# Full macaron layer (FFN, ALiBi attention, FFN) as one raw five-engine program: weight dequantisation, split-precision matmuls, shared SBUF regions and hand-written semaphores

A Trainium2 kernel in raw Bass, reviewed for correctness before it was run.

## The reference

~~~python
import numpy as np
import jax
import jax.numpy as jnp
def _softmax(x, axis=-1):
    return jax.nn.softmax(x, axis=axis)
def _gelu(x):
    return jax.nn.gelu(x, approximate=True)
def _silu(x):
    return jax.nn.silu(x)
def _sigmoid(x):
    return jax.nn.sigmoid(x)
def _layernorm(x, axis=-1, eps=1e-05):
    m = jnp.mean(x, axis=axis, keepdims=True)
    v = jnp.var(x, axis=axis, keepdims=True)
    return (x - m) / jnp.sqrt(v + eps)
def _scatter_add(tgt, idx, src, axis=0):
    return tgt.at[idx].add(src)
def _segment_sum(src, seg, n):
    return jax.ops.segment_sum(src, seg, n)
kernel_name = 'mk_macaron_d1_jaxref_r8_6ebb4d'
def setup_inputs(seed: int=0):
    np.random.seed(seed)
    _w = jnp.asarray
    def _L0_attn_setup():
        import jax, jax.numpy as jnp
        import numpy as np
        D_MODEL = 256
        N_HEADS = 16
        SEQ_LEN = 256
        BATCH = 2
        BIAS_MAX = 8.0
        def alibi_bias(n_heads, seq_len, dtype):
            pos = jnp.arange(1 - seq_len, 1, dtype=dtype)
            m = jnp.arange(1, n_heads + 1, dtype=dtype) * (BIAS_MAX / n_heads)
            slopes = 1.0 / 2.0 ** m
            return pos[None, :] * slopes[:, None]
        key = jax.random.key(seed)
        k1, k2, k3 = jax.random.split(key, 3)
        s = 1.0 / np.sqrt(D_MODEL)
        x = jax.random.normal(k1, (BATCH, SEQ_LEN, D_MODEL), dtype=jnp.float32)
        Wqkv = jax.random.normal(k2, (3 * D_MODEL, D_MODEL), dtype=jnp.float32) * s
        b_qkv = jnp.zeros((3 * D_MODEL,), dtype=jnp.float32)
        Wout = jax.random.normal(k3, (D_MODEL, D_MODEL), dtype=jnp.float32) * s
        b_out = jnp.zeros((D_MODEL,), dtype=jnp.float32)
        return {'x': x, 'Wqkv': Wqkv, 'b_qkv': b_qkv, 'Wout': Wout, 'b_out': b_out}
    _L0_attn_in = _L0_attn_setup()
    def _L0_ffn_setup():
        import jax, jax.numpy as jnp
        import numpy as np
        BLOCK_SIZE = 32
        HIDDEN_SIZE = 256
        MLP_DIM = 2048
        NVFP4_LUT = jnp.array([0.0, 0.5, 1.0, 1.5, 2.0, 3.0, 4.0, 6.0, 0.0, -0.5, -1.0, -1.5, -2.0, -3.0, -4.0, -6.0], dtype=jnp.float32)
        def dequant_nvfp4(W_packed, scales, block=BLOCK_SIZE):
            N = W_packed.shape[0]
            low = W_packed & 15
            high = W_packed >> 4 & 15
            idx = jnp.stack([low, high], axis=-1).reshape(N, -1)
            vals = NVFP4_LUT[idx]
            K = vals.shape[1]
            vals = vals.reshape(N, K // block, block) * scales[:, :, None]
            return vals.reshape(N, K)
        key = jax.random.key(seed)
        ks = jax.random.split(key, 7)
        x = jax.random.normal(ks[0], (4, 32, HIDDEN_SIZE), dtype=jnp.float32)
        gate_W_packed = jax.random.randint(ks[1], (MLP_DIM, HIDDEN_SIZE // 2), 0, 32, dtype=jnp.int32)
        gate_scales = jax.random.uniform(ks[2], (MLP_DIM, HIDDEN_SIZE // BLOCK_SIZE), dtype=jnp.float32) * 0.1 + 0.001
        up_W_packed = jax.random.randint(ks[3], (MLP_DIM, HIDDEN_SIZE // 2), 0, 32, dtype=jnp.int32)
        up_scales = jax.random.uniform(ks[4], (MLP_DIM, HIDDEN_SIZE // BLOCK_SIZE), dtype=jnp.float32) * 0.1 + 0.001
        down_W_packed = jax.random.randint(ks[5], (HIDDEN_SIZE, MLP_DIM // 2), 0, 32, dtype=jnp.int32)
        down_scales = jax.random.uniform(ks[6], (HIDDEN_SIZE, MLP_DIM // BLOCK_SIZE), dtype=jnp.float32) * 0.1 + 0.001
        return {'x': x, 'gate_W_packed': gate_W_packed, 'gate_scales': gate_scales, 'up_W_packed': up_W_packed, 'up_scales': up_scales, 'down_W_packed': down_W_packed, 'down_scales': down_scales}
    _L0_ffn_in = _L0_ffn_setup()
    _d = {'L0_attn_x': _L0_attn_in['x'], 'L0_attn_Wqkv': _L0_attn_in['Wqkv'], 'L0_attn_b_qkv': _L0_attn_in['b_qkv'], 'L0_attn_Wout': _L0_attn_in['Wout'], 'L0_attn_b_out': _L0_attn_in['b_out'], 'L0_ffn_gate_W_packed': _L0_ffn_in['gate_W_packed'], 'L0_ffn_gate_scales': _L0_ffn_in['gate_scales'], 'L0_ffn_up_W_packed': _L0_ffn_in['up_W_packed'], 'L0_ffn_up_scales': _L0_ffn_in['up_scales'], 'L0_ffn_down_W_packed': _L0_ffn_in['down_W_packed'], 'L0_ffn_down_scales': _L0_ffn_in['down_scales']}
    _x0 = _d['L0_attn_x']
    _d['L0_attn_x'] = jax.random.normal(jax.random.fold_in(jax.random.key(seed), 1), (8, 256, 256), dtype=_x0.dtype)
    del _x0
    return _d
def reference(L0_attn_x, L0_attn_Wqkv, L0_attn_b_qkv, L0_attn_Wout, L0_attn_b_out, L0_ffn_gate_W_packed, L0_ffn_gate_scales, L0_ffn_up_W_packed, L0_ffn_up_scales, L0_ffn_down_W_packed, L0_ffn_down_scales):
    def _L0_attn_ref(x, Wqkv, b_qkv, Wout, b_out):
        import jax, jax.numpy as jnp
        import numpy as np
        D_MODEL = 256
        N_HEADS = 16
        SEQ_LEN = 256
        BATCH = 2
        BIAS_MAX = 8.0
        def alibi_bias(n_heads, seq_len, dtype):
            pos = jnp.arange(1 - seq_len, 1, dtype=dtype)
            m = jnp.arange(1, n_heads + 1, dtype=dtype) * (BIAS_MAX / n_heads)
            slopes = 1.0 / 2.0 ** m
            return pos[None, :] * slopes[:, None]
        B, S, D = x.shape
        H = N_HEADS
        hd = D // H
        scale = 1.0 / jnp.sqrt(jnp.asarray(hd, dtype=x.dtype))
        qkv = x @ Wqkv.T + b_qkv
        q, k, v = jnp.split(qkv, 3, axis=-1)
        q = q.reshape(B, S, H, hd)
        k = k.reshape(B, S, H, hd)
        v = v.reshape(B, S, H, hd)
        scores = jnp.einsum('bqhd,bkhd->bhqk', q, k) * scale
        bias = alibi_bias(H, S, x.dtype)
        scores = scores + bias[None, :, None, :]
        causal = jnp.tril(jnp.ones((S, S), dtype=bool))
        scores = jnp.where(causal[None, None, :, :], scores, jnp.asarray(-1000000000.0, dtype=x.dtype))
        p = jax.nn.softmax(scores, axis=-1)
        ctx = jnp.einsum('bhqk,bkhd->bqhd', p, v).reshape(B, S, D)
        return ctx @ Wout.T + b_out
    def _L0_ffn_ref(x, gate_W_packed, gate_scales, up_W_packed, up_scales, down_W_packed, down_scales):
        import jax, jax.numpy as jnp
        import numpy as np
        BLOCK_SIZE = 32
        HIDDEN_SIZE = 256
        MLP_DIM = 2048
        NVFP4_LUT = jnp.array([0.0, 0.5, 1.0, 1.5, 2.0, 3.0, 4.0, 6.0, 0.0, -0.5, -1.0, -1.5, -2.0, -3.0, -4.0, -6.0], dtype=jnp.float32)
        def dequant_nvfp4(W_packed, scales, block=BLOCK_SIZE):
            N = W_packed.shape[0]
            low = W_packed & 15
            high = W_packed >> 4 & 15
            idx = jnp.stack([low, high], axis=-1).reshape(N, -1)
            vals = NVFP4_LUT[idx]
            K = vals.shape[1]
            vals = vals.reshape(N, K // block, block) * scales[:, :, None]
            return vals.reshape(N, K)
        B, S, H = x.shape
        xt = x.reshape(B * S, H)
        Wg = dequant_nvfp4(gate_W_packed, gate_scales)
        Wu = dequant_nvfp4(up_W_packed, up_scales)
        Wd = dequant_nvfp4(down_W_packed, down_scales)
        gate = jnp.einsum('th,nh->tn', xt, Wg)
        up = jnp.einsum('th,nh->tn', xt, Wu)
        gelu = jnp.tanh(0.7978845608028654 * (gate + 0.044715 * gate ** 3)) * gate * 0.5 + gate * 0.5
        inter = gelu * up
        out = jnp.einsum('tn,hn->th', inter, Wd)
        return out.reshape(B, S, H)
    x = L0_attn_x
    x = x + 0.5 * _L0_ffn_ref(_layernorm(x, axis=-1), L0_ffn_gate_W_packed, L0_ffn_gate_scales, L0_ffn_up_W_packed, L0_ffn_up_scales, L0_ffn_down_W_packed, L0_ffn_down_scales)
    x = x + _L0_attn_ref(_layernorm(x, axis=-1), L0_attn_Wqkv, L0_attn_b_qkv, L0_attn_Wout, L0_attn_b_out)
    x = x + 0.5 * _L0_ffn_ref(_layernorm(x, axis=-1), L0_ffn_gate_W_packed, L0_ffn_gate_scales, L0_ffn_up_W_packed, L0_ffn_up_scales, L0_ffn_down_W_packed, L0_ffn_down_scales)
    return x
_drawn_inputs = setup_inputs
def setup_inputs(seed=0):
    import zlib
    import numpy as np
    out = dict(_drawn_inputs(seed))
    spreads = {'L0_attn_b_qkv': (0.0, 0.49), 'L0_attn_b_out': (0.0, 0.492)}
    factors = {}
    for name, (base, spread) in spreads.items():
        noise = np.random.default_rng([zlib.crc32(name.encode()), seed]).standard_normal(out[name].shape)
        drawn = base * np.exp(spread * noise) if base else spread * noise
        out[name] = jnp.asarray(drawn.astype(out[name].dtype))
    for name, factor in factors.items():
        out[name] = (out[name] * factor).astype(out[name].dtype)
    return out
~~~

## The kernel

A first version; none has passed the check yet.

The kernel keeps X and all dequantised weights resident in SBUF and runs half-FFN, causal ALiBi attention and half-FFN over four 512-token tiles. Operands are split into float32r high and low parts so that fast matmuls keep near-fp32 accuracy. Attention stacks the parts of Q and K, the ALiBi bias and the negated row maximum as extra contraction rows, and a ones column in `Vx` yields the softmax denominator. Phase-local buffers share one SBUF region, and every engine is ordered by counting semaphores inside hardware loops.

~~~python
from contextlib import ExitStack
import numpy as np
import concourse.bass as bass
from concourse import mybir
F32, F32R, F16, BF16, I32 = (mybir.dt.float32, mybir.dt.float32r, mybir.dt.float16,
                             mybir.dt.bfloat16, mybir.dt.int32)
ALU = mybir.AluOpType
ACT = mybir.ActivationFunctionType
AX = mybir.AxisListType
P = 128
D = 256
KT = D // P
MLP = 2048
NT = MLP // P
B, S = 8, 256
TILE = 512
TILES = B * S // TILE
SUB = TILE // P
H, HD = 16, 16
PAIRS = H // 2
HALF = PAIRS // 2
CH = 512
CHUNKS = MLP // CH
NCH = CH // P
EPS = 1e-5
EXP_SHIFT = 15 * float(np.log(2.0))
MASKED = -1e30
VP = 3 * HD + 1
VW = 64
def macaron_kernel(nc, x, gate_pk, gate_sc, up_pk, up_sc, down_pk, down_sc, wqkv, bqk, bv, wout, bout, aux, out):
    ctx = ExitStack()
    with ctx:
        cursor = [nc.sbuf_base]
        def place(name, shape, dt, at=None):
            size = int(np.prod(shape[1:])) * (2 if dt in (F16, BF16) else 4)
            if at is None:
                at = (cursor[0] + 31) // 32 * 32
                cursor[0] = at + size
            return nc.alloc_sbuf_tensor_at(name, shape, dt, offset=at), at + size
        def sb(name, shape, dt):
            return place(name, shape, dt)[0]
        def sem(name):
            return ctx.enter_context(nc.semaphore(name))
        WG = sb("WG", [P, 2, KT, MLP], F32R)
        WU = sb("WU", [P, 2, KT, MLP], F32R)
        WD = sb("WD", [P, NT, 2, D], F32R)
        WQ = sb("WQ", [P, 2, KT, 3 * D], F32R)
        WO = sb("WO", [P, 2, KT, D], F32R)
        X = sb("X", [P, TILES * SUB, D], F32)
        yT = sb("yT", [P, 2, KT, TILE], F32R)
        yn = sb("yn", [P, SUB, D], F32)
        ident = sb("ident", [P, P], F32)
        identb = sb("identb", [P, P], BF16)
        mask = sb("mask", [P, 2, P], BF16)
        maskT = sb("maskT", [P, 2, P], BF16)
        bqk_sb = sb("bqk_sb", [P, 4], F32)
        bqk_s = sb("bqk_s", [P, 4], F32)
        bv_sb = sb("bv_sb", [P, D], F32)
        bo_sb = sb("bo_sb", [P, D], F32)
        st6 = sb("st6", [P, SUB, 6], F32)
        mv = sb("mv", [P, SUB, 2], F32)
        ve = sb("ve", [P, SUB], F32)
        rstd = sb("rstd", [P, SUB], F32)
        mhalf = sb("mhalf", [P, SUB], F32)
        shift = sb("shift", [P, 1], F32)
        mx = sb("mx", [P, 2, 2, 2, HALF], F32)
        NM = sb("NM", [P, 2, 2, 2, 2, HALF], F32)
        rc = sb("rc", [P, 2, 8], F32)
        region = (cursor[0] + 31) // 32 * 32
        QS, e = place("QS", [P, PAIRS, S], F32R, region)
        KS, region2 = place("KS", [P, PAIRS, S], F32R, e)
        pk, e = place("pk", [P, 2, CH], I32, region)
        sc, e = place("sc", [P, 2, CH], F32, e)
        dT, e = place("dT", [P, 2, CH], I32, e)
        dU, e = place("dU", [P, 2, CH], I32, e)
        assert e <= region2
        ih, e = place("ih", [P, 3, TILE], F32R, region2)
        il, e = place("il", [P, 3, TILE], F32R, e)
        gb, e = place("gb", [P, 2, TILE], F32, e)
        tb, e = place("tb", [P, 2, TILE], F32, e)
        wf, e = place("wf", [P, 2, CH], F32, e)
        wqs, e = place("wqs", [P, KT, 3 * D], F32, e)
        wos, e = place("wos", [P, KT, D], F32, e)
        end_a = e
        HL, e = place("HL", [P, 4, 2, S], F32R, region2)
        v32, e = place("v32", [P, 2, D], F32, e)
        vr, e = place("vr", [P, 2, D], F32, e)
        Vx, e = place("Vx", [P, 2, H, VW], BF16, e)
        Pf, e = place("Pf", [P, 2, 2, 384], F32, e)
        Ph, e = place("Ph", [P, 2, 2, 384], F16, e)
        Pl, e = place("Pl", [P, 2, 2, 384], F16, e)
        cs, e = place("cs", [P, 2, 8, HD], F32, e)
        cx, e = place("cx", [P, 2, D], F32, e)
        CT, e = place("CT", [P, 2, KT, S], F32R, e)
        MT, e = place("MT", [16, 2, S], F32R, e)
        auxs, _ = place("auxs", [16, PAIRS, S], F32, region2)
        auxr, _ = place("auxr", [16, PAIRS, S], F32R, region2 + PAIRS * S * 4)
        assert max(e, end_a) <= nc.sbuf_usable_end, (e, end_a, nc.sbuf_usable_end)
        ps = ctx.enter_context(nc.psum_tensor("ps", [P, 8, 512], F32))
        x_first = sem("x_first")
        x_rest = sem("x_rest")
        pk_in = [sem(f"pk_in{b}") for b in range(2)]
        sc_in = [sem(f"sc_in{b}") for b in range(2)]
        wa_in = sem("wa_in")
        aux_in = sem("aux_in")
        const_done = sem("const_done")
        const_init = sem("const_init")
        vx_ones = sem("vx_ones")
        dec1 = sem("dec1")
        dec2 = sem("dec2")
        w_f = sem("w_f")
        w_hi = sem("w_hi")
        w_lo = sem("w_lo")
        wa_hi = sem("wa_hi")
        wa_lo = sem("wa_lo")
        bn1 = sem("bn1")
        bn2 = sem("bn2")
        ve_done = sem("ve_done")
        rstd_done = sem("rstd_done")
        yn_done = sem("yn_done")
        xt_done = sem("xt_done")
        yh_done = sem("yh_done")
        yl_done = sem("yl_done")
        g_ready = sem("g_ready")
        u_ready = sem("u_ready")
        gelu_done = sem("gelu_done")
        inter_done = sem("inter_done")
        hi_done = sem("hi_done")
        lo_done = sem("lo_done")
        d_done = sem("d_done")
        xa_done = sem("xa_done")
        x_done = sem("x_done")
        aux_r = sem("aux_r")
        aux_st = sem("aux_st")
        qk_ready = sem("qk_ready")
        qk_hi = sem("qk_hi")
        qk_lo = sem("qk_lo")
        v_ready = sem("v_ready")
        v_sum = sem("v_sum")
        v_1 = sem("v_1")
        v_r = sem("v_r")
        v_2 = sem("v_2")
        v_3 = sem("v_3")
        stk = sem("stk")
        s_ready = sem("s_ready")
        mx_done = sem("mx_done")
        nm_done = sem("nm_done")
        mt_ready = sem("mt_ready")
        mt_copied = sem("mt_copied")
        m_rows = sem("m_rows")
        st_ready = sem("st_ready")
        exp_done = sem("exp_done")
        pl_done = sem("pl_done")
        pv_done = sem("pv_done")
        red_done = sem("red_done")
        rc_done = sem("rc_done")
        cx_done = sem("cx_done")
        ct_ready = sem("ct_ready")
        ct_hi = sem("ct_hi")
        ct_lo = sem("ct_lo")
        o_ready = sem("o_ready")
        xb_done = sem("xb_done")
        ax_done = sem("ax_done")
        stored = sem("stored")
        ROUNDS = [(w, c) for c in range(CHUNKS) for w in range(3)]
        def codes(w, c):
            return (gate_pk, up_pk, down_pk)[w][:, c * CH:(c + 1) * CH]
        def scales(w, c):
            return (gate_sc, up_sc, down_sc)[w][:, c * CH:(c + 1) * CH]
        def weights(w, c, par, part):
            if w < 2:
                return (WG, WU)[w][:, part, par, c * CH:(c + 1) * CH]
            return WD[:, 2 * (2 * c) + par:2 * (2 * c + 1) + par + 1:2, part, :]
        def split2(ap, w):
            return ap if w < 2 else ap.rearrange("p (j h) -> p j h", j=2)
        block = ctx.enter_context(nc.Block())
        @block.sync
        def _(sp):
            xv = x.rearrange("b (s p) d -> p (b s) d", p=P)
            ov = out.rearrange("b (s p) d -> p (b s) d", p=P)
            for r, (w, c) in enumerate(ROUNDS):
                if r >= 2:
                    sp.wait_ge(dec1, 2 * (r - 1))
                sp.dma_start(pk[:, r % 2, :], codes(w, c)).then_inc(pk_in[r % 2], 16)
                if r >= 2:
                    sp.wait_ge(w_f, 2 * (r - 1))
                sp.dma_start(sc[:, r % 2, :], scales(w, c)).then_inc(sc_in[r % 2], 16)
                if r == 0:
                    sp.dma_start(X[:, 0:SUB, :], xv[:, 0:SUB, :]).then_inc(x_first, 16)
                if r == 1:
                    sp.dma_start(X[:, SUB:, :], xv[:, SUB:, :]).then_inc(x_rest, 16)
            sp.dma_start(wqs[:], wqkv).then_inc(wa_in, 16)
            sp.dma_start(wos[:], wout).then_inc(wa_in, 16)
            sp.dma_start(bqk_sb[:], bqk).then_inc(wa_in, 16)
            sp.dma_start(bv_sb[:], bv.partition_broadcast(P)).then_inc(wa_in, 16)
            sp.dma_start(bo_sb[:], bout.partition_broadcast(P)).then_inc(wa_in, 16)
            sp.wait_ge(x_done, TILES)
            sp.dma_start(auxs[:], aux).then_inc(aux_in, 16)
            sp.wait_ge(aux_r, 1)
            for a in range(2):
                sp.dma_start(KS[64 * a + 48:64 * a + 52, :, :].bitcast(F32), auxr[4 * a:4 * a + 4, :, :].bitcast(F32)).then_inc(aux_st, 16)
                sp.dma_start(QS[64 * a + 48:64 * a + 50, :, :].bitcast(F32), auxr[8 + 2 * a:10 + 2 * a, :, :].bitcast(F32)).then_inc(aux_st, 16)
            def stack_rows(c):
                sp.wait_ge(st_ready, 8 * c)
                sp.wait_ge(qk_hi, 4 * c + 4)
                sp.wait_ge(qk_lo, 4 * c + 4)
                for t, dst in ((0, QS), (1, KS)):
                    for g, part in enumerate(((0, 0, 1), (0, 1, 0))[t]):
                        for a in range(2):
                            row = 64 * a + 16 * g
                            sp.dma_start(dst[row:row + HD, :, :].bitcast(F32),
                                         HL[:, 2 * t + a, part, :].bitcast(F32)).then_inc(stk, 16)
            def max_rows(c, hf):
                sp.wait_ge(mt_copied, 2 * c + hf + 1)
                for a in range(2):
                    for part in range(2):
                        r = 8 * a + 4 * part
                        sp.dma_start(QS[64 * a + 50 + part:64 * a + 51 + part, HALF * hf:HALF * hf + HALF, :].bitcast(F32),
                                     MT[r:r + 4, hf, :].bitcast(F32)).then_inc(m_rows, 16)
            with sp.Fori(0, TILES) as i:
                for b in range(2):
                    stack_rows(2 * i + b)
                    max_rows(2 * i + b, 0)
                    max_rows(2 * i + b, 1)
            with sp.Fori(0, TILES) as i:
                first = sp.snap(SUB * i)
                sp.wait_ge(x_done, TILES + 1 + i)
                sp.dma_start(ov[:, bass.ds(first, SUB), :], X[:, bass.ds(first, SUB), :]).then_inc(stored, 16)
            sp.wait_ge(stored, 16 * TILES)
        @block.gpsimd
        def _(pool):
            for t, v in ((ident, 0.0), (identb, 0.0), (mask, 0.0), (maskT, 0.0), (mhalf, -0.5), (shift, EXP_SHIFT)):
                pool.memset(t[:], v).then_inc(const_init, 1)
            pool.wait_ge(const_init, 6)
            for t in (ident, identb):
                pool.affine_select(out=t[:, :], in_=t[:, :], compare_op=ALU.not_equal, fill=1.0, base=0,
                                   pattern=[[-1, P]], channel_multiplier=1).then_inc(const_done, 1)
            pool.affine_select(out=mask[:], in_=mask[:], compare_op=ALU.is_ge, fill=MASKED, base=0,
                               pattern=[[0, 2], [-1, P]], channel_multiplier=1).then_inc(const_done, 1)
            pool.affine_select(out=maskT[:], in_=maskT[:], compare_op=ALU.is_ge, fill=MASKED, base=0,
                               pattern=[[0, 2], [1, P]], channel_multiplier=-1).then_inc(const_done, 1)
            def inv_std(k):
                n = pool.snap(SUB * (k + 1))
                pool.wait_ge(const_init, 6)
                pool.wait_ge(bn2, n)
                pool.tensor_scalar(ve[:, :], mv[:, :, 1], EPS, None, ALU.add).then_inc(ve_done, 1)
                pool.wait_ge(ve_done, k + 1)
                pool.tensor_tensor(rstd[:, :], ve[:, :], mhalf[:, :], ALU.pow).then_inc(rstd_done, 1)
            def w_low(r):
                w, c = ROUNDS[r]
                for par in range(2):
                    k = 2 * r + par
                    pool.wait_ge(w_hi, k + 1)
                    pool.tensor_tensor(weights(w, c, par, 1), split2(wf[:, par, :], w),
                                       weights(w, c, par, 0).bitcast(F32), ALU.subtract).then_inc(w_lo, 1)
            inv_std(0)
            for r in range(len(ROUNDS)):
                w_low(r)
                if r == 5:
                    inv_std(1)
            with pool.Fori(0, TILES - 1) as i:
                inv_std(2 + i)
            pool.wait_ge(x_done, TILES)
            pool.memset(Vx[:, :, :, 3 * HD], 1.0).then_inc(vx_ones, 1)
            with pool.Fori(0, TILES) as i:
                inv_std(TILES + 1 + i)
                for b in range(2):
                    c = 2 * i + b
                    pool.wait_ge(v_1, c + 1)
                    pool.tensor_tensor(vr[:], v32[:], Vx[:, :, :, 0:HD], ALU.subtract).then_inc(v_r, 1)
                    pool.wait_ge(v_2, c + 1)
                    pool.tensor_tensor(Vx[:, :, :, 2 * HD:3 * HD], vr[:], Vx[:, :, :, HD:2 * HD],
                                       ALU.subtract).then_inc(v_3, 1)
            with pool.Fori(0, TILES) as i:
                inv_std(2 * TILES + 1 + i)
        @block.scalar
        def _(act):
            def y_high(k, bank):
                act.wait_ge(xt_done, k + 1)
                for kt in range(KT):
                    act.activation(yT[:, 0, kt, :], ps[:, bank[kt], :], ACT.Copy).then_inc(yh_done, 1)
            def w_high(r):
                w, c = ROUNDS[r]
                for par in range(2):
                    k = 2 * r + par
                    act.wait_ge(w_f, k + 1)
                    act.activation(weights(w, c, par, 0), split2(wf[:, par, :], w), ACT.Copy).then_inc(w_hi, 1)
            def ffn_tile(t, k, first=False):
                for n in range(NT):
                    act.wait_ge(g_ready, NT * t + n + 1)
                    if n >= 2 or not first:
                        act.wait_ge(inter_done, NT * t + n - 1)
                    act.activation(gb[:, n % 2, :], ps[:, 4 + n % 2, :], ACT.Gelu_apprx_tanh).then_inc(gelu_done, 1)
                    act.wait_ge(inter_done, NT * t + n + 1)
                    if n == 0 and not first:
                        act.wait_ge(d_done, NT * t)
                    if n >= 3:
                        act.wait_ge(d_done, NT * t + n - 2)
                    act.activation(ih[:, n % 3, :], tb[:, n % 2, :], ACT.Copy).then_inc(hi_done, 1)
                    if first and n % NCH == 0 and n // NCH + 1 < CHUNKS:
                        for w in range(3):
                            w_high(3 * (n // NCH + 1) + w)
                y_high(k + 1, (4, 6))
            y_high(0, (4, 6))
            for w in range(3):
                w_high(w)
            ffn_tile(0, 0, first=True)
            act.wait_ge(wa_in, 80)
            act.activation(WQ[:, 0, :, 0:D], wqs[:, :, 0:D], ACT.Copy, scale=0.25).then_inc(wa_hi, 1)
            act.activation(WQ[:, 0, :, D:3 * D], wqs[:, :, D:3 * D], ACT.Copy).then_inc(wa_hi, 1)
            act.activation(WO[:, 0, :, :], wos[:], ACT.Copy).then_inc(wa_hi, 1)
            with act.Fori(0, TILES - 1) as i:
                ffn_tile(1 + i, 1 + i)
            act.wait_ge(aux_in, 16)
            act.activation(auxr[:], auxs[:], ACT.Copy).then_inc(aux_r, 1)
            def qk_high(c):
                act.wait_ge(stk, 192 * c)
                for b in range(4):
                    act.wait_ge(qk_ready, 4 * c + b + 1)
                    act.activation(HL[:, b, 0, :], ps[:, 6 + b // 2, S * (b % 2):S * (b % 2) + S], ACT.Identity,
                                   bias=bqk_s[:, b:b + 1]).then_inc(qk_hi, 1)
            def v_parts(c):
                act.wait_ge(pv_done, 8 * c)
                act.wait_ge(v_sum, c + 1)
                act.activation(Vx[:, :, :, 0:HD], v32[:].rearrange("p t (h d) -> p t h d", h=H),
                               ACT.Copy).then_inc(v_1, 1)
                act.wait_ge(v_r, c + 1)
                act.activation(Vx[:, :, :, HD:2 * HD], vr[:].rearrange("p t (h d) -> p t h d", h=H),
                               ACT.Copy).then_inc(v_2, 1)
            def max_copy(c, hf):
                act.wait_ge(mt_ready, 2 * c + hf + 1)
                act.wait_ge(m_rows, 128 * c)
                act.activation(MT[:, hf, :], ps[0:16, 7, 0:S], ACT.Copy).then_inc(mt_copied, 1)
            def exps(c, p):
                act.wait_ge(st_ready, 8 * c + p + 1)
                u = p % 2
                if p >= 2:
                    act.wait_ge(pv_done, 8 * c + p - 1)
                act.activation(Ph[:, u], ps[:, 2:4, 0:384], ACT.Exp, bias=shift[:, 0:1]).then_inc(exp_done, 1)
                if p >= 2:
                    act.wait_ge(pl_done, 8 * c + p - 1)
                act.activation(Pf[:, u], ps[:, 2:4, 0:384], ACT.Exp, bias=shift[:, 0:1]).then_inc(exp_done, 1)
            with act.Fori(0, TILES) as i:
                for b in range(2):
                    c = 2 * i + b
                    qk_high(c)
                    v_parts(c)
                    if b == 1:
                        y_high(TILES + 1 + i, (6, 7))
                    max_copy(c, 0)
                    max_copy(c, 1)
                    for p in range(PAIRS):
                        exps(c, p)
                    act.wait_ge(ct_ready, c + 1)
                    act.activation(CT[:, 0], ps[:, 6, :].rearrange("p (k t) -> p k t", k=KT),
                                   ACT.Copy).then_inc(ct_hi, 1)
            with act.Fori(0, TILES) as i:
                ffn_tile(TILES + i, 2 * TILES + i)
        @block.vector
        def _(dve):
            def stats(k, tile):
                for s in range(SUB):
                    dve.bn_stats(st6[:, s, :], X[:, bass.ds(SUB * tile + s, 1), :].rearrange("p s d -> p (s d)")).then_inc(bn1, 1)
                n = dve.snap(SUB * (k + 1))
                dve.wait_ge(x_rest if not (isinstance(k, int) and k == 0) else x_first, 16)
                dve.wait_ge(bn1, n)
                for s in range(SUB):
                    dve.bn_aggr(mv[:, s, :], st6[:, s, :]).then_inc(bn2, 1)
            def normalise(k, tile):
                dve.wait_ge(rstd_done, k + 1)
                if not (isinstance(k, int) and k == 0):
                    dve.wait_ge(xt_done, k)
                for s in range(SUB):
                    dve.tensor_scalar(yn[:, s, :], X[:, bass.ds(SUB * tile + s, 1), :].rearrange("p s d -> p (s d)"),
                                      mv[:, s, 0:1], rstd[:, s:s + 1], ALU.subtract, ALU.mult).then_inc(yn_done, 1)
            def y_low(k, bank):
                for kt in range(KT):
                    dve.wait_ge(yh_done, KT * k + kt + 1)
                    dve.tensor_tensor(yT[:, 1, kt, :], ps[:, bank[kt], :], yT[:, 0, kt, :].bitcast(F32),
                                      ALU.subtract).then_inc(yl_done, 1)
            def dequant(r):
                w, c = ROUNDS[r]
                u = r % 2
                dve.wait_ge(pk_in[u], 16 * (r // 2 + 1))
                for par in range(2):
                    dve.tensor_scalar(dT[:, par, :], pk[:, u, :], 28 - 4 * par, 19, ALU.logical_shift_left,
                                      ALU.arith_shift_right).then_inc(dec1, 1)
                for par in range(2):
                    dve.wait_ge(dec1, 2 * r + par + 1)
                    dve.tensor_scalar(dU[:, par, :], dT[:, par, :], 0x8E00, None, ALU.bitwise_and).then_inc(dec2, 1)
                dve.wait_ge(sc_in[u], 16 * (r // 2 + 1))
                for par in range(2):
                    dve.wait_ge(dec2, 2 * r + par + 1)
                    if r >= 1:
                        dve.wait_ge(w_lo, 2 * (r - 1) + par + 1)
                    dve.scalar_tensor_tensor(out=wf[:, par, :], in0=dU[:, par, :].bitcast(F16)[:, 0::2],
                                             scalar=float(2 ** 14), in1=sc[:, u, :], op0=ALU.mult,
                                             op1=ALU.mult).then_inc(w_f, 1)
            def ffn_tile(t, k, tile, nxt, first=False):
                for n in range(NT):
                    dve.wait_ge(u_ready, NT * t + n + 1)
                    dve.wait_ge(gelu_done, NT * t + n + 1)
                    if n >= 2 or not first:
                        dve.wait_ge(hi_done, NT * t + n - 1)
                        dve.wait_ge(lo_done, NT * t + n - 1)
                    dve.tensor_tensor(tb[:, n % 2, :], ps[:, 6 + n % 2, :], gb[:, n % 2, :],
                                      ALU.mult).then_inc(inter_done, 1)
                    dve.wait_ge(hi_done, NT * t + n + 1)
                    dve.tensor_tensor(il[:, n % 3, :], tb[:, n % 2, :], ih[:, n % 3, :].bitcast(F32),
                                      ALU.subtract).then_inc(lo_done, 1)
                    if n == 4:
                        stats(k + 1, nxt)
                    if n == 7:
                        normalise(k + 1, nxt)
                    if first and n % NCH == 0 and n // NCH + 1 < CHUNKS:
                        for w in range(3):
                            dequant(3 * (n // NCH + 1) + w)
                y_low(k + 1, (4, 6))
                dve.wait_ge(d_done, NT * (t + 1))
                xt = X[:, bass.ts(tile, SUB), :]
                dve.scalar_tensor_tensor(out=xt, in0=ps[:, 0:4, 0:D], scalar=0.5, in1=xt, op0=ALU.mult,
                                         op1=ALU.add).then_inc(xa_done, 1)
                dve.wait_ge(xa_done, t + 1)
                dve.scalar_tensor_tensor(out=xt, in0=ps[:, 0:4, D:2 * D], scalar=0.5, in1=xt, op0=ALU.mult,
                                         op1=ALU.add).then_inc(x_done, 1)
            dve.wait_ge(x_first, 16)
            stats(0, 0)
            dequant(0)
            normalise(0, 0)
            dequant(1)
            y_low(0, (4, 6))
            dequant(2)
            dve.wait_ge(x_rest, 16)
            ffn_tile(0, 0, 0, 1, first=True)
            dve.wait_ge(wa_in, 80)
            dve.wait_ge(wa_hi, 3)
            dve.scalar_tensor_tensor(out=WQ[:, 1, :, 0:D], in0=wqs[:, :, 0:D], scalar=0.25,
                                     in1=WQ[:, 0, :, 0:D].bitcast(F32), op0=ALU.mult, op1=ALU.subtract).then_inc(wa_lo, 1)
            dve.tensor_tensor(WQ[:, 1, :, D:3 * D], wqs[:, :, D:3 * D], WQ[:, 0, :, D:3 * D].bitcast(F32),
                              ALU.subtract).then_inc(wa_lo, 1)
            dve.tensor_tensor(WO[:, 1], wos[:], WO[:, 0].bitcast(F32), ALU.subtract).then_inc(wa_lo, 1)
            dve.tensor_scalar(bqk_s[:, 0:2], bqk_sb[:, 0:2], 0.25, None, ALU.mult).then_inc(wa_lo, 1)
            dve.tensor_copy(bqk_s[:, 2:4], bqk_sb[:, 2:4]).then_inc(wa_lo, 1)
            with dve.Fori(0, TILES - 1) as i:
                ffn_tile(1 + i, 1 + i, 1 + i, (i + 2) & (TILES - 1))
            def qk_low(c):
                for b in range(4):
                    dve.wait_ge(qk_hi, 4 * c + b + 1)
                    dve.scalar_tensor_tensor(out=HL[:, b, 1, :], in0=ps[:, 6 + b // 2, S * (b % 2):S * (b % 2) + S],
                                             scalar=bqk_s[:, b:b + 1], in1=HL[:, b, 0, :].bitcast(F32),
                                             op0=ALU.add, op1=ALU.subtract).then_inc(qk_lo, 1)
            def v_add(c):
                dve.wait_ge(v_ready, c + 1)
                dve.wait_ge(v_3, c)
                dve.tensor_tensor(v32[:], ps[:, 6, :].rearrange("p (t d) -> p t d", t=2),
                                  bv_sb[:].unsqueeze(1).to_broadcast([P, 2, D]), ALU.add).then_inc(v_sum, 1)
            def maxima(c, p):
                hf, pp = p // HALF, p % HALF
                dve.wait_ge(s_ready, 8 * c + p + 1)
                dve.tensor_reduce(mx[:, hf, 1, :, pp], ps[:, 0:2, 0:256], AX.X, ALU.max)
                dve.tensor_reduce(mx[:, hf, 0, :, pp], ps[:, 0:2, 256:384], AX.X, ALU.max).then_inc(mx_done, 1)
            def neg_max(c, hf):
                k = 2 * c + hf
                dve.wait_ge(mx_done, 4 * k + 4)
                dve.wait_ge(mt_ready, k)
                m = mx[:, hf]
                nh, nl = NM[:, hf, :, :, 0, :], NM[:, hf, :, :, 1, :]
                dve.tensor_scalar(nh.bitcast(F32R), m, -1.0, None, ALU.mult).then_inc(nm_done, 1)
                dve.wait_ge(nm_done, 2 * k + 1)
                dve.scalar_tensor_tensor(out=nl.bitcast(F32R), in0=m, scalar=-1.0, in1=nh, op0=ALU.mult,
                                         op1=ALU.subtract).then_inc(nm_done, 1)
            def p_low(c, p):
                u = p % 2
                dve.wait_ge(exp_done, 16 * c + 2 * p + 2)
                if p >= 2:
                    dve.wait_ge(pv_done, 8 * c + p - 1)
                dve.tensor_tensor(Pl[:, u], Pf[:, u], Ph[:, u], ALU.subtract).then_inc(pl_done, 1)
            def context(c, hf):
                k = 2 * c + hf
                dve.wait_ge(pv_done, 4 * k + 4)
                dve.wait_ge(cx_done, k)
                for qt in range(2):
                    o = ps[:, 4 + qt, 0:8 * VP].rearrange("p (h v) -> p h v", v=VP)
                    dve.tensor_reduce(cs[:, qt], o[:, :, 0:3 * HD].rearrange("p h (t d) -> p h d t", t=3),
                                      AX.X, ALU.add).then_inc(red_done, 1)
                o = ps[:, 4:6, 0:8 * VP].rearrange("p q (h v) -> p q h v", v=VP)
                dve.reciprocal(rc[:], o[:, :, :, 3 * HD]).then_inc(rc_done, 1)
                dve.wait_ge(red_done, 2 * k + 2)
                dve.wait_ge(rc_done, k + 1)
                dve.wait_ge(ct_ready, c)
                dve.tensor_tensor(cx[:, :, P * hf:P * hf + P].rearrange("p q (h d) -> p q h d", h=8), cs[:],
                                  rc[:].unsqueeze(3).to_broadcast([P, 2, 8, HD]), ALU.mult).then_inc(cx_done, 1)
            def finish(c):
                dve.wait_ge(ct_hi, c + 1)
                dve.tensor_tensor(CT[:, 1], ps[:, 6, :].rearrange("p (k t) -> p k t", k=KT),
                                  CT[:, 0].bitcast(F32), ALU.subtract).then_inc(ct_lo, 1)
                xt = X[:, bass.ts(c, 2), :]
                dve.tensor_tensor(xt, xt, bo_sb[:].unsqueeze(1).to_broadcast([P, 2, D]), ALU.add).then_inc(xb_done, 1)
                dve.wait_ge(xb_done, c + 1)
                dve.wait_ge(o_ready, c + 1)
                dve.tensor_tensor(xt, xt, ps[:, 7, :].rearrange("p (t d) -> p t d", t=2), ALU.add).then_inc(ax_done, 1)
            with dve.Fori(0, TILES) as i:
                k = TILES + 1 + i
                nxt = (i + 1) & (TILES - 1)
                stats(k, nxt)
                normalise(k, nxt)
                for b in range(2):
                    c = 2 * i + b
                    qk_low(c)
                    v_add(c)
                    if b == 1:
                        y_low(k, (6, 7))
                    for p in range(PAIRS):
                        maxima(c, p)
                        if p % HALF == HALF - 1:
                            neg_max(c, p // HALF)
                    for p in range(PAIRS):
                        p_low(c, p)
                        if p == HALF:
                            context(c, 0)
                    context(c, 1)
                    finish(c)
            with dve.Fori(0, TILES) as i:
                ffn_tile(TILES + i, 2 * TILES + i, i, (i + 1) & (TILES - 1))
        @block.tensor
        def _(pe):
            def transpose_y(k, bank):
                pe.wait_ge(yn_done, SUB * (k + 1))
                for kt in range(KT):
                    for s in range(SUB):
                        mm = pe.transpose(ps[:, bank[kt], P * s:P * s + P], yn[:, s, kt::KT], ident[:, :])
                mm.then_inc(xt_done, 1)
            def product(out, w, col, rhs_h, rhs_l, start=True):
                for kt in range(KT):
                    for j, (a, b) in enumerate(((0, rhs_h), (1, rhs_h), (0, rhs_l))):
                        mm = pe.matmul(out, w[:, a, kt, col], b(kt), start=(kt == 0 and j == 0),
                                       stop=(kt == KT - 1 and j == 2))
                return mm
            def down(t, n, first):
                pe.wait_ge(hi_done, NT * t + n + 1)
                pe.wait_ge(lo_done, NT * t + n + 1)
                if n == 0 and not first:
                    pe.wait_ge(x_done, t)
                for s in range(SUB):
                    tok = slice(P * s, P * s + P)
                    pe.matmul(ps[:, s, :], ih[:, n % 3, tok], WD[:, n, :, :], start=(n == 0), stop=False,
                              skip_group_check=True)
                    mm = pe.matmul(ps[:, s, 0:D], il[:, n % 3, tok], WD[:, n, 0, :], start=False,
                                   stop=(n == NT - 1), skip_group_check=True)
                mm.then_inc(d_done, 1)
            def ffn_tile(t, k, first=False):
                pe.wait_ge(yh_done, KT * (k + 1))
                pe.wait_ge(yl_done, KT * (k + 1))
                yh, yl = (lambda kt: yT[:, 0, kt, :]), (lambda kt: yT[:, 1, kt, :])
                for n in range(NT):
                    col = slice(P * n, P * n + P)
                    if first and n % NCH == 0:
                        pe.wait_ge(w_lo, 6 * (n // NCH) + 2)
                    if n >= 2 or not first:
                        pe.wait_ge(gelu_done, NT * t + n - 1)
                    product(ps[:, 4 + n % 2, :], WG, col, yh, yl).then_inc(g_ready, 1)
                    if first and n % NCH == 0:
                        pe.wait_ge(w_lo, 6 * (n // NCH) + 4)
                    if n >= 2 or not first:
                        pe.wait_ge(inter_done, NT * t + n - 1)
                    product(ps[:, 6 + n % 2, :], WU, col, yh, yl).then_inc(u_ready, 1)
                    if n == NT - 1:
                        pe.wait_ge(gelu_done, NT * t + NT - 1)
                        pe.wait_ge(inter_done, NT * t + NT - 1)
                        transpose_y(k + 1, (4, 6))
                    if n >= 2:
                        if first and (n - 2) % NCH == 0:
                            pe.wait_ge(w_lo, 6 * ((n - 2) // NCH) + 6)
                        down(t, n - 2, first)
                down(t, NT - 2, first)
                down(t, NT - 1, first)
            pe.wait_ge(const_done, 4)
            transpose_y(0, (4, 6))
            ffn_tile(0, 0, first=True)
            with pe.Fori(0, TILES - 1) as i:
                ffn_tile(1 + i, 1 + i)
            pe.wait_ge(x_done, TILES)
            pe.wait_ge(wa_lo, 5)
            pe.wait_ge(gelu_done, NT * TILES)
            pe.wait_ge(inter_done, NT * TILES)
            def qk_project(c, b2):
                tok = slice(S * b2, S * b2 + S)
                pe.wait_ge(ct_lo, c)
                for b in range(4):
                    if b == 2:
                        pe.wait_ge(ax_done, c)
                    product(ps[:, 6 + b // 2, S * (b % 2):S * (b % 2) + S], WQ, slice(P * b, P * b + P),
                            lambda kt: yT[:, 0, kt, tok], lambda kt: yT[:, 1, kt, tok]).then_inc(qk_ready, 1)
            def v_project(c, b2):
                pe.wait_ge(qk_lo, 4 * c + 2)
                for t in range(2):
                    tok = slice(S * b2 + P * t, S * b2 + P * t + P)
                    for kt in range(KT):
                        for j, (a, w) in enumerate(((0, 0), (0, 1), (1, 0))):
                            mm = pe.matmul(ps[:, 6, D * t:D * t + D], yT[:, a, kt, tok], WQ[:, w, kt, 2 * D:3 * D],
                                           start=(kt == 0 and j == 0), stop=(kt == KT - 1 and j == 2))
                mm.then_inc(v_ready, 1)
            def scores(c, p):
                if p == 0:
                    pe.wait_ge(stk, 192 * (c + 1))
                pe.wait_ge(mx_done, 8 * c + p)
                for a in range(2):
                    r = slice(64 * a, 64 * a + 50)
                    pe.matmul(ps[:, a, 0:256], QS[r, p, P:2 * P], KS[r, p, 0:2 * P], start=True, stop=False,
                              skip_group_check=True)
                    pe.matmul(ps[:, a, 256:384], QS[r, p, 0:P], KS[r, p, 0:P], start=False, stop=False,
                              skip_group_check=True)
                for a in range(2):
                    mm = pe.matmul(ps[:, a, 128:384], identb[:, :], mask[:].rearrange("p a b -> p (a b)"), start=False,
                                   stop=True, skip_group_check=True)
                mm.then_inc(s_ready, 1)
            def transpose_max(c, hf):
                k = 2 * c + hf
                pe.wait_ge(nm_done, 2 * k + 2)
                pe.wait_ge(qk_lo, 4 * c + 4)
                pe.wait_ge(mt_copied, k)
                for qt in range(2):
                    mm = pe.transpose(ps[0:16, 7, P * qt:P * qt + P],
                                      NM[:, hf, qt].rearrange("p a l h -> p (a l h)"), ident[:, :])
                mm.then_inc(mt_ready, 1)
            def scores_t(c, p):
                if p % HALF == 0:
                    pe.wait_ge(m_rows, 64 * (2 * c + p // HALF + 1))
                pe.wait_ge(exp_done, 16 * c + 2 * p)
                for a in range(2):
                    r = slice(64 * a, 64 * a + 52)
                    pe.matmul(ps[:, 2 + a, 128:384], KS[r, p, 0:P], QS[r, p, 0:2 * P], start=True, stop=False,
                              skip_group_check=True)
                    pe.matmul(ps[:, 2 + a, 0:128], KS[r, p, P:2 * P], QS[r, p, P:2 * P], start=False, stop=False,
                              skip_group_check=True)
                for a in range(2):
                    mm = pe.matmul(ps[:, 2 + a, 0:256], identb[:, :], maskT[:].rearrange("p a b -> p (a b)"), start=False,
                                   stop=True, skip_group_check=True)
                mm.then_inc(st_ready, 1)
            def values(c, p):
                if p == 0:
                    pe.wait_ge(v_3, c + 1)
                if p % HALF == 0:
                    pe.wait_ge(rc_done, 2 * c + p // HALF)
                pe.wait_ge(pl_done, 8 * c + p + 1)
                for a in range(2):
                    h = 2 * p + a
                    o = slice(VP * (h % 8), VP * (h % 8) + VP)
                    for qt, kt, col in ((0, 0, 128), (1, 0, 256), (1, 1, 0)):
                        for j, src in enumerate((Ph, Pl)):
                            mm = pe.matmul(ps[:, 4 + qt, o], src[:, p % 2, a, col:col + P], Vx[:, kt, h, 0:VP],
                                           start=(h % 8 == 0 and kt == 0 and j == 0), stop=(kt == qt and j == 1),
                                           skip_group_check=True)
                mm.then_inc(pv_done, 1)
            def transpose_ctx(c):
                pe.wait_ge(cx_done, 2 * c + 2)
                pe.wait_ge(v_sum, c + 1)
                for kt in range(KT):
                    for t in range(2):
                        mm = pe.transpose(ps[:, 6, S * kt + P * t:S * kt + P * t + P], cx[:, t, P * kt:P * kt + P],
                                          ident[:, :])
                mm.then_inc(ct_ready, 1)
            def out_project(c):
                pe.wait_ge(ct_lo, c + 1)
                pe.wait_ge(mt_copied, 2 * c + 2)
                for t in range(2):
                    for kt in range(KT):
                        for j, (a, w) in enumerate(((0, 0), (0, 1), (1, 0))):
                            mm = pe.matmul(ps[:, 7, D * t:D * t + D], CT[:, a, kt, P * t:P * t + P], WO[:, w, kt, :],
                                           start=(kt == 0 and j == 0), stop=(kt == KT - 1 and j == 2))
                mm.then_inc(o_ready, 1)
            pe.wait_ge(aux_st, 64)
            with pe.Fori(0, TILES) as i:
                pe.wait_ge(yh_done, KT * (TILES + 1 + i))
                pe.wait_ge(yl_done, KT * (TILES + 1 + i))
                for b in range(2):
                    c = 2 * i + b
                    qk_project(c, b)
                    v_project(c, b)
                    if b == 1:
                        pe.wait_ge(v_sum, c + 1)
                        pe.wait_ge(qk_lo, 4 * c + 4)
                        transpose_y(TILES + 1 + i, (6, 7))
                        pe.wait_ge(yl_done, KT * (TILES + 2 + i))
                    for p in range(PAIRS):
                        scores(c, p)
                        if p == HALF:
                            transpose_max(c, 0)
                    transpose_max(c, 1)
                    scores_t(c, 0)
                    for p in range(PAIRS):
                        if p + 1 < PAIRS:
                            scores_t(c, p + 1)
                        values(c, p)
                    transpose_ctx(c)
                    out_project(c)
            pe.wait_ge(ax_done, B)
            with pe.Fori(0, TILES) as i:
                ffn_tile(TILES + i, 2 * TILES + i)
def _bits12(v):
    b = v.astype(np.float32).view(np.uint32)
    return ((b + 0x7FF + ((b >> 12) & 1)) & np.uint32(0xFFFFF000)).view(np.float32)
def _stack_constants():
    pos = np.arange(1 - S, 1, dtype=np.float32)
    m = np.arange(1, H + 1, dtype=np.float32) * np.float32(8.0 / H)
    slopes = (np.float32(1.0) / np.float32(2.0) ** m).astype(np.float32)
    bias = (pos[None, :] * slopes[:, None]).astype(np.float32)
    hi = _bits12(bias)
    lo = bias - hi
    rows = np.ones((16, PAIRS, S), np.float32)
    for a in range(2):
        rows[4 * a] = hi[a::2]
        rows[4 * a + 1] = lo[a::2]
    return rows
def kernel(**inputs):
    import concourse.bacc as bacc
    from concourse.bass_utils import run_bass_kernel_spmd
    a = {k: np.asarray(v) for k, v in inputs.items()}
    cont = np.ascontiguousarray
    blk = MLP // (2 * P)
    def columns(w):
        return cont(w.T.reshape(w.shape[1], blk, P, 2).transpose(0, 1, 3, 2).reshape(w.shape[1], MLP))
    def spread(s):
        return cont(np.repeat(s, P // s.shape[0], axis=0))
    dpk = a["L0_ffn_down_W_packed"]
    dsc = a["L0_ffn_down_scales"]
    W = a["L0_attn_Wqkv"]
    bq = a["L0_attn_b_qkv"]
    def by_parity(m):
        return m.reshape(PAIRS, 2, HD, -1).transpose(1, 2, 0, 3).reshape(D, -1)
    Wr = np.concatenate([by_parity(W[0:D]), by_parity(W[D:2 * D]), W[2 * D:]])
    bqk = np.concatenate([by_parity(bq[0:D]), by_parity(bq[D:2 * D])]).reshape(4, P).T
    arrays = {
        "in_x": cont(a["L0_attn_x"]),
        "in_gate_pk": columns(a["L0_ffn_gate_W_packed"]),
        "in_gate_sc": spread(columns(a["L0_ffn_gate_scales"])),
        "in_up_pk": columns(a["L0_ffn_up_W_packed"]),
        "in_up_sc": spread(columns(a["L0_ffn_up_scales"])),
        "in_down_pk": cont(dpk.T.reshape(blk, P, D).transpose(1, 0, 2).reshape(P, MLP)),
        "in_down_sc": spread(cont(dsc.T.reshape(blk, 8, D).transpose(1, 0, 2).reshape(8, MLP))),
        "in_wqkv": cont(Wr.T.reshape(P, KT, 3 * D)),
        "in_bqk": cont(bqk),
        "in_bv": cont(bq[2 * D:]),
        "in_wout": cont(a["L0_attn_Wout"].T.reshape(KT, P, D).transpose(1, 0, 2)),
        "in_bout": cont(a["L0_attn_b_out"]),
        "in_aux": _stack_constants(),
    }
    nc = bacc.Bacc("TRN2", target_bir_lowering=False, num_devices=1)
    args = [nc.dram_tensor(n, v.shape, mybir.dt.from_np(v.dtype), kind="ExternalInput").ap()
            for n, v in arrays.items()]
    args.append(nc.dram_tensor("out_0", (B, S, D), F32, kind="ExternalOutput").ap())
    macaron_kernel(nc, *args)
    r = run_bass_kernel_spmd(nc, [arrays], core_ids=[0])
    return r.results[0]["out_0"]
~~~

## The check

The check is the build for the chip, then a run in the instruction-level simulator with its race detector on. The run must end, and the outputs must be finite and agree with the reference within bounds. The ways it can end:

A. it passes
B. a data race: two accesses to the same memory (SBUF, PSUM or DRAM) that nothing orders, a PSUM bank conflict among them
C. a semaphore race: a wait that different increments can meet, or an increment or clear that is not ordered with a wait and can change what the wait sees
D. deadlock or hang: instructions wait on each other for ever, whether the build finds the cycle, the simulator stops, or the run times out
E. NaN or inf turns up in an output or on the way
F. wrong values: finite, but they differ from the reference by more than the check allows
G. a read of memory that was never written or still holds another tile's data, or an access out of bounds
H. the build refuses the kernel: no space, an operand or instruction that the hardware rules do not allow, or a check of the builder such as low-precision accumulation
I. the chip stops the program with an error

## The review, before the run

**Shared SBUF region (highest risk).** Byte offsets from `region2`:
- Phase 1: `ih` 0, `il` 6144, `gb` 12288, `tb` 16384, `wf` 20480, `wqs` 24576, `wos` 30720–32768.
- Attention: `HL` 0–8192, `v32` 8192, `vr` 10240, `Vx` 12288–16384, `Pf` 16384 and onward.
- Constants: `auxs` 0–8192, `auxr` 8192–16384, on partitions 0–15.

So `auxr` covers `v32`, `vr` and all of `Vx` on partitions 0–15.
- `HL`, `v32` and ACT's writes to `Vx` come after PE's `pe.wait_ge(aux_st, 64)`, so they are safe.
- The ones column is not. Pool runs `pool.wait_ge(x_done, TILES)` and then `pool.memset(Vx[:, :, :, 3 * HD], 1.0)`.
- ACT writes `auxr` after `aux_in`, whose DMA also waits only for `x_done`. The four `aux_st` DMAs then read `auxr`.
- Nothing orders the memset against that ACT write or those DMA reads. `vx_ones` is incremented and never awaited, and Pool never waits for `aux_st`.

This is a write/write race, and a write/read race, on partitions 0–15. In the likely timing the memset lands first and ACT then overwrites the ones for keys 0–15 and 128–143. The low half of 1.0 is zero, so denominators would be wrong even without a detector.

**PSUM banks in the Q/K projection.** `qk_project` puts blocks 0 and 1 in bank 6.
- PE starts block 1 at once, while ACT reads block 0 from the same bank. DVE's `qk_low` of block 0 also overlaps ACT's read of block 1. Bank 7 repeats the pattern.
- The columns are disjoint. The Trainium skill's PSUM page still calls two engines on one bank and quadrant a collision.

**Semaphore `m_rows`.** Both halves' DMAs increment it. `max_rows(c, 1)` does not wait for half 0 to land. `scores_t(c, 0)` waits for `64 * (2c + 1)`, which increments from half 1 could help to meet. This lies later in the run.

**FFN phases: checked.**
- Dequant: rounds r and r−2 share `pk`/`sc`, guarded by `dec1` and `w_f` at 2(r−1). `wf` is guarded by `w_lo`.
- `w_lo` thresholds 6c+2, 6c+4 and 6c+6 match two increments per round.
- `tb` and `gb` (two deep) and `ih`/`il` (three deep) are guarded by `hi_done`, `inter_done` and `d_done`.
- Pool's `inv_std(1)` after round 5 matches `stats` at n=4, before `dequant(6)`. There is no cycle.
- Gate and up banks 4–7 alternate. `transpose_y` waits for 15 gelus and 15 products. Banks 0–3 wait for `x_done`.
- LayerNorm indices run 0–12 consistently on DVE, Pool, ACT and PE.

**Attention counts: checked.**
- `stk` is 12×16 = 192 per batch, and `m_rows` is 128 per batch.
- `exp_done` is 16 per batch. `pv_done` and `pl_done` are 8 each.
- `context(c, 0)` runs after pair 4's `p_low`, and PE's pair 4 waits for `rc_done`. This closes without deadlock.

**Layouts and numerics: checked.**
- Shifting by 28 or 24 and then 19, with mask 0x8E00, gives fp16 that scales by 2^14 to exact FP4 values.
- The packed-column, scale, parity and `WD` orders agree.
- Both causal masks and the three context blocks line up. Start flags leave unwritten columns to be overwritten, as intended.
- exp is shifted to at most 2^15, inside fp16.

**Space.** About 202 KB per partition is used, within roughly 208 KiB.

**Builder doubts.** Pool's `tensor_tensor(vr[:], v32[:], Vx[:, :, :, 0:HD], …)` mixes [P,2,256] with [P,2,16,16], although ACT's matching calls rearrange. The stacking DMAs pair [16,8,256] with [128,256]. `snap` is called on plain integers. `QS` and `KS` receive float32r data through F32 views. A strict builder could refuse any of these.

**Least trusted place:** the `Vx` ones memset over live `auxr`. It is reached before the first Q/K projection, ahead of the bank and `m_rows` doubts.

Chances: A 2%, B 64%, C 6%, D 2%, E 3%, F 5%, G 2%, H 15%, I 1%.

Forecast: B.

## The result

The version failed with a data race.

~~~text
RaceCondition: Single-core race (core 0)
WRITE(auxr_99) without proper synchronization with prior op WRITE(Vx_90) which is Pool instruction #50, but this WRITE is only synchronized with Pool instructions through #49.
Prior Instruction I-366 :  PL Memset wait:S[x_done]>=4 out=[dt.bfloat16@Vx_90_set+48:[[2048, 128], [64, 32]]] mode=Const constant=16256  update:S[vx_ones]++1
Current Instruction I-709 : ACT Activation wait:S[aux_in]>=16 out=[dt.float32r@auxr_99_set:[[2048, 16], [1, 2048]]] in=[dt.float32@auxs_98_set:[[2048, 16], [1, 2048]], 0, 1, 0] func=ActivationFunctionType.Copy  update:S[aux_r]++1
~~~

## The repair

A later version passed the same check. Against the failing version:

~~~diff
--- before.py
+++ after.py
@@ -62,6 +62,8 @@
         ve = sb("ve", [P, SUB], F32)
         rstd = sb("rstd", [P, SUB], F32)
         mhalf = sb("mhalf", [P, SUB], F32)
+        epst = sb("epst", [P, SUB], F32)
+        carry = sb("carry", [P, 1], F32)
         shift = sb("shift", [P, 1], F32)
         mx = sb("mx", [P, 2, 2, 2, HALF], F32)
         NM = sb("NM", [P, 2, 2, 2, 2, HALF], F32)
@@ -147,7 +149,7 @@
         nm_done = sem("nm_done")
         mt_ready = sem("mt_ready")
         mt_copied = sem("mt_copied")
-        m_rows = sem("m_rows")
+        m_rows = [sem(f"m_rows{h}") for h in range(2)]
         st_ready = sem("st_ready")
         exp_done = sem("exp_done")
         pl_done = sem("pl_done")
@@ -216,7 +218,7 @@
                     for part in range(2):
                         r = 8 * a + 4 * part
                         sp.dma_start(QS[64 * a + 50 + part:64 * a + 51 + part, HALF * hf:HALF * hf + HALF, :].bitcast(F32),
-                                     MT[r:r + 4, hf, :].bitcast(F32)).then_inc(m_rows, 16)
+                                     MT[r:r + 4, hf, :].bitcast(F32)).then_inc(m_rows[hf], 16)
             with sp.Fori(0, TILES) as i:
                 for b in range(2):
                     stack_rows(2 * i + b)
@@ -229,9 +231,9 @@
             sp.wait_ge(stored, 16 * TILES)
         @block.gpsimd
         def _(pool):
-            for t, v in ((ident, 0.0), (identb, 0.0), (mask, 0.0), (maskT, 0.0), (mhalf, -0.5), (shift, EXP_SHIFT)):
+            for t, v in ((ident, 0.0), (identb, 0.0), (mask, 0.0), (maskT, 0.0), (mhalf, -0.5), (epst, EPS), (shift, EXP_SHIFT)):
                 pool.memset(t[:], v).then_inc(const_init, 1)
-            pool.wait_ge(const_init, 6)
+            pool.wait_ge(const_init, 7)
             for t in (ident, identb):
                 pool.affine_select(out=t[:, :], in_=t[:, :], compare_op=ALU.not_equal, fill=1.0, base=0,
                                    pattern=[[-1, P]], channel_multiplier=1).then_inc(const_done, 1)
@@ -240,10 +242,8 @@
             pool.affine_select(out=maskT[:], in_=maskT[:], compare_op=ALU.is_ge, fill=MASKED, base=0,
                                pattern=[[0, 2], [1, P]], channel_multiplier=-1).then_inc(const_done, 1)
             def inv_std(k):
-                n = pool.snap(SUB * (k + 1))
-                pool.wait_ge(const_init, 6)
-                pool.wait_ge(bn2, n)
-                pool.tensor_scalar(ve[:, :], mv[:, :, 1], EPS, None, ALU.add).then_inc(ve_done, 1)
+                pool.wait_ge(bn2, SUB * (k + 1))
+                pool.tensor_tensor(ve[:, :], mv[:, :, 1], epst[:, :], ALU.add).then_inc(ve_done, 1)
                 pool.wait_ge(ve_done, k + 1)
                 pool.tensor_tensor(rstd[:, :], ve[:, :], mhalf[:, :], ALU.pow).then_inc(rstd_done, 1)
             def w_low(r):
@@ -260,7 +260,7 @@
                     inv_std(1)
             with pool.Fori(0, TILES - 1) as i:
                 inv_std(2 + i)
-            pool.wait_ge(x_done, TILES)
+            pool.wait_ge(aux_st, 64)
             pool.memset(Vx[:, :, :, 3 * HD], 1.0).then_inc(vx_ones, 1)
             with pool.Fori(0, TILES) as i:
                 inv_std(TILES + 1 + i)
@@ -316,7 +316,7 @@
             def qk_high(c):
                 act.wait_ge(stk, 192 * c)
                 for b in range(4):
-                    act.wait_ge(qk_ready, 4 * c + b + 1)
+                    act.wait_ge(qk_ready, 4 * c + 2 * (b // 2) + 2)
                     act.activation(HL[:, b, 0, :], ps[:, 6 + b // 2, S * (b % 2):S * (b % 2) + S], ACT.Identity,
                                    bias=bqk_s[:, b:b + 1]).then_inc(qk_hi, 1)
             def v_parts(c):
@@ -329,7 +329,7 @@
                                ACT.Copy).then_inc(v_2, 1)
             def max_copy(c, hf):
                 act.wait_ge(mt_ready, 2 * c + hf + 1)
-                act.wait_ge(m_rows, 128 * c)
+                act.wait_ge(m_rows[hf], 64 * c)
                 act.activation(MT[:, hf, :], ps[0:16, 7, 0:S], ACT.Copy).then_inc(mt_copied, 1)
             def exps(c, p):
                 act.wait_ge(st_ready, 8 * c + p + 1)
@@ -361,9 +361,8 @@
             def stats(k, tile):
                 for s in range(SUB):
                     dve.bn_stats(st6[:, s, :], X[:, bass.ds(SUB * tile + s, 1), :].rearrange("p s d -> p (s d)")).then_inc(bn1, 1)
-                n = dve.snap(SUB * (k + 1))
-                dve.wait_ge(x_rest if not (isinstance(k, int) and k == 0) else x_first, 16)
-                dve.wait_ge(bn1, n)
+                dve.wait_ge(bn1, SUB * (k + 1))
+                dve.memset(carry[:], 0.0)
                 for s in range(SUB):
                     dve.bn_aggr(mv[:, s, :], st6[:, s, :]).then_inc(bn2, 1)
             def normalise(k, tile):
@@ -445,7 +444,7 @@
                 ffn_tile(1 + i, 1 + i, 1 + i, (i + 2) & (TILES - 1))
             def qk_low(c):
                 for b in range(4):
-                    dve.wait_ge(qk_hi, 4 * c + b + 1)
+                    dve.wait_ge(qk_hi, 4 * c + 2 * (b // 2) + 2)
                     dve.scalar_tensor_tensor(out=HL[:, b, 1, :], in0=ps[:, 6 + b // 2, S * (b % 2):S * (b % 2) + S],
                                              scalar=bqk_s[:, b:b + 1], in1=HL[:, b, 0, :].bitcast(F32),
                                              op0=ALU.add, op1=ALU.subtract).then_inc(qk_lo, 1)
@@ -625,7 +624,7 @@
                 mm.then_inc(mt_ready, 1)
             def scores_t(c, p):
                 if p % HALF == 0:
-                    pe.wait_ge(m_rows, 64 * (2 * c + p // HALF + 1))
+                    pe.wait_ge(m_rows[p // HALF], 64 * (c + 1))
                 pe.wait_ge(exp_done, 16 * c + 2 * p)
                 for a in range(2):
                     r = slice(64 * a, 64 * a + 52)
@@ -670,6 +669,7 @@
                                            start=(kt == 0 and j == 0), stop=(kt == KT - 1 and j == 2))
                 mm.then_inc(o_ready, 1)
             pe.wait_ge(aux_st, 64)
+            pe.wait_ge(vx_ones, 1)
             with pe.Fori(0, TILES) as i:
                 pe.wait_ge(yh_done, KT * (TILES + 1 + i))
                 pe.wait_ge(yl_done, KT * (TILES + 1 + i))
~~~

## Which parts matter

Each of these was run through the same check:

- the repair without its part at lines 243 to 263 (from `n = pool.snap(SUB * (k + 1))`) of the failing version: failed with a data race, as before
- the repair without its part at lines 364 to 448 (from `n = dve.snap(SUB * (k + 1))`) of the failing version: failed with a data race ("PsumBankConflict: PSUM bank conflict (core 0): DVE READ(ps) and the earlier Activation READ(ps) both use PSUM bank 6, partitions 0-31, and nothing orders them: the earlier instruction is Activation instruction #168 and engine DVE is only synchronized with Activation instructions through #167. Two engines may not access one 2048-byte PSUM bank within the same 32-partition quadrant at the same time, reads included and whether or not their bytes overlap (here partitions 0-127 on Activation and 0-127 on DVE): the bank is one single-ported RAM per partition a")

## Why

**The fault.** Two buffers with overlapping addresses are written by two engines that nothing orders.

- From `region2`, `HL` takes 8192 bytes, and `v32` and `vr` take 2048 each. `Vx` therefore lies at 12288–16384.
- `auxr` is placed at `region2 + PAIRS * S * 4`, which is 8192, and is 8192 bytes long. On partitions 0–15 it covers all of `Vx`.

**Order of events.** Both writers start from the same event, on separate paths.

- Pool: `pool.wait_ge(x_done, TILES)`, then `pool.memset(Vx[:, :, :, 3 * HD], 1.0)`.
- SP: `sp.wait_ge(x_done, TILES)`, then the `auxs` load. ACT then runs `act.wait_ge(aux_in, 16)` and `act.activation(auxr[:], auxs[:], ACT.Copy)`.

After `x_done` no semaphore links the two paths. The memset's own `vx_ones` is awaited by no engine. That is what the message says. The prior write is the memset, waiting on `S[x_done]>=4`. The current write is the ACT copy, waiting on `S[aux_in]>=16`. ACT is known to follow Pool only through #49, and the memset is #50.

In the reported order the memset ran first, so ACT's copy would overwrite the ones on partitions 0–15, which hold keys 0–15 and 128–143. The opposite order is also unsafe. A memset landing between the ACT write and the DMAs that copy `auxr` into `KS` and `QS` would damage the bias rows and the rows of ones.

**What removes it.** The line is `pool.wait_ge(aux_st, 64)` in place of the `x_done` wait.

- Exactly four DMAs increment `aux_st`, by 16 each, so 64 means that all of them have landed.
- They read `auxr`, and SP issues them after `aux_r`, which ACT raises with its write. The memset now follows both the write and the reads.
- The chain still begins at `x_done`, so the first FFN's use of the region stays ordered.

This is a cure: the order it adds is the one the shared memory needs. The run without lines 243 to 263 failed with a data race, as before. That part also contains the `inv_std` rewrite (the `epst` operand, with the snap and the `const_init` wait dropped). The run alone does not separate the two, but the tool's two operands do, because `inv_std` touches neither `Vx` nor `auxr`.

**A second fault behind the first.** In `qk_low`, `dve.wait_ge(qk_hi, 4 * c + b + 1)` lets DVE read block 0 once ACT has finished block 0. ACT may then be reading block 1, in the same bank 6. The run without lines 364 to 448 ended in exactly that conflict: a DVE read and an Activation read of bank 6, with DVE synchronized one Activation instruction short. The repair waits for `4 * c + 2 * (b // 2) + 2`, so ACT has finished both blocks of a bank before DVE starts. The `stats` edits in the same part (`carry`, and the dropped snap and `x_rest` wait) touch no PSUM. No run shows whether they are needed.

**Not isolated by any run shown.**

- The paired wait in `qk_high` would keep ACT's read of block 0 from meeting PE's write of block 1.
- The split of `m_rows` would stop half 1's DMAs from helping to meet half 0's count.
- `pe.wait_ge(vx_ones, 1)` orders PE after the memset directly. PE already waits for `v_3`, which later Pool work raises.

Whether any of these is required for the pass is not run.

## On a chip

Yes: by the code, the overlap is real memory. ACT's copy would probably land after the memset, because a DMA stands in front of it and the Trainium skill's DMA page puts a DMA's fixed cost at about 2 µs; the softmax denominators would then lose the ones for keys 0–15 and 128–143. The bank conflict behind it would be harmful too where the two reads overlap in time, since the Trainium skill's PSUM page says that two engines on one bank and quadrant at once raise a collision error and that colliding reads return wrong data, reads against reads included.

## The review in hindsight

The review was right in both letter and place. The deciding step was to lay out byte offsets from `region2` for the constants as well as for the attention buffers, and then ask what follows the memset: "`vx_ones` is incremented and never awaited, and Pool never waits for `aux_st`." The tool names the same two writes, and the repair adds that very wait.

Its second doubt also held. "DVE's `qk_low` of block 0 also overlaps ACT's read of block 1" is the bank 6 conflict that appears when the `qk_low` part is left out. The `m_rows` doubt was met by a change in the repair, but no run isolates it.

One detail is too broad. "The low half of 1.0 is zero" describes most of the overwritten words, but rows 0 and 1 of `auxr` hold bias parts of heads whose slopes are not powers of two, so those partitions can receive other low bits. The conclusion that the denominators break stands.

Of the builder doubts, the shapes in `tensor_tensor(vr[:], v32[:], Vx[:, :, :, 0:HD], …)` and the F32 views on the stacking DMAs proved harmless, since the passing version keeps both. The snaps were accepted as well, since the failing version ran.

## What to carry to other kernels

When buffers of different phases share addresses, write out the byte range and the partitions of each, one-time constants and staging buffers included, and require for each overlapping pair a semaphore chain (or, where both accesses are one engine's, a wait or an explicit drain) from the last access of one to the first write of the other. Two engines released by the same event are not ordered with each other by it, and a semaphore that is incremented but never awaited is a good place to start looking. When several engines read one PSUM bank in pieces, let the second engine wait until the first has finished with the whole bank, since disjoint columns and read-only access do not excuse the overlap.
